# A change to a kernel

A Trainium2 kernel in raw Bass. Each change is traced through the code before it is run; then its result is given, and at the end why.

## The inputs

From the reference program:

~~~python
kernel_name = 'mk_audio_tower_d1_tok_audfeat512_r4_f1a555'
~~~

The reference program's inputs, by name, type and shape:

~~~text
x: float32 [64, 375, 128]
L0_tok_weight: float32 [128, 384]
L0_tok_bias: float32 [128]
L0_attn_Wk: float32 [128, 128]
L0_attn_bk: float32 [128]
L0_attn_Wq: float32 [128, 128]
L0_attn_bq: float32 [128]
L0_attn_Wv: float32 [128, 128]
L0_attn_bv: float32 [128]
L0_attn_Wp: float32 [128, 128]
L0_attn_bp: float32 [128]
L0_ffn_gate_w: float32 [8, 128]
L0_ffn_gate_b: float32 [8]
L0_ffn_sw1: float32 [2, 512, 128]
L0_ffn_sb1: float32 [2, 512]
L0_ffn_sw2: float32 [2, 128, 512]
L0_ffn_sb2: float32 [2, 128]
L0_ffn_rw1: float32 [8, 512, 128]
L0_ffn_rb1: float32 [8, 512]
L0_ffn_rw2: float32 [8, 128, 512]
L0_ffn_rb2: float32 [8, 128]
~~~

## The kernel

This version passes the check below. Parts that the changes do not touch are left out, as marked.

~~~python
from contextlib import ExitStack
import concourse.bass as bass
from concourse import mybir
F32 = mybir.dt.float32
F16 = mybir.dt.float16
BF16 = mybir.dt.bfloat16
I32 = mybir.dt.int32
ALU = mybir.AluOpType
ACT = mybir.ActivationFunctionType
X = mybir.AxisListType.X
ABSMAX = bass.bass_isa.ReduceOp.max
P = 128
B = 64
T = 125
CTX = 3
D = 128
E = 8
NS = 2
NE = E + NS
F = 512
FC = F // P
TOP = 2
EPS = 1e-5
GROUP = 4
NG = B // GROUP
GT = GROUP * T
TILE = 256
SUB = TILE // P
PART_GROUPS = (7, 9)
PART_B = [n * GROUP for n in PART_GROUPS]
PART_TILES = [(n * T * TOP + E * (TILE - 1)) // TILE for n in PART_B]
PART_TILES = [n + n % 2 for n in PART_TILES]
MAXB = max(PART_B)
PTILES = max(PART_TILES)
NTILES = sum(PART_TILES)
SLOTS = NTILES * TILE
MAXT = -(-MAXB * T // TILE)
SJ = B // 2
SJA = 4
WCOLS = NE * F
WGROUPS = 8
WSTEP = WCOLS // WGROUPS
TOPBITS = 0x7F800000
SCATTERS_PER_STEP = 1
ZROWS = 2
EXP_LN_TABLE = 6
GELU_TABLE = 10
LIFT = 2.0 ** 14
LEAST = 2.0 ** -40
def build(nc, d, out):
    x_tok = nc.dram_tensor("x_tok", [B * T, 2 * D], F16).ap()
    x_slots = nc.dram_tensor("x_slots", [SLOTS, 2 * D], F16).ap()
    y_slots = nc.dram_tensor("y_slots", [SLOTS, D], F32).ap()
    with ExitStack() as ctx:
        def sb(name, shape, dt):
            return ctx.enter_context(nc.sbuf_tensor(name, shape, dt))
        def psum(name, shape, dt):
            return ctx.enter_context(nc.psum_tensor(name, shape, dt))
        def sem(name):
            return ctx.enter_context(nc.semaphore(name))
# ... lines 61 to 65 left out
        v_ps, wp_ps = q_ps, qs_ps
        s_ps, t1_ps = xp_ps[:, 0, :], xp_ps[:, 1, :]
        lg_ps = t1_ps
        t2_ps, h_ps = y_ps[:, 0, :], y_ps[:, 1, :]
        pv_ps = t2_ps
        def rank_banks(h):
            n = PART_B[h] * E
            return (t2_ps[0:T, 0:n], t2_ps[0:T, n:2 * n] if h == 0 else h_ps[0:T, 0:n])
        wt = sb("wt", [P, CTX, D], F32)
        wmat = sb("wmat", [P, 6, D], F32)
        rope = sb("rope", [P, 4, T], F32)
        colb = sb("colb", [P, 4], F32)
        rowb = sb("rowb", [P, 5, D], F32)
        gateb = sb("gateb", [P, E], F32)
        ident = sb("ident", [P, P], F32)
        identh = sb("identh", [P, P], F16)
        maskl = sb("maskl", [P, 2, P], BF16)
        tri = sb("tri", [P, 2, P], BF16)
# ... lines 84 to 87 left out
        gatew = sb("gatew", [P, E], F32)
        b1 = sb("b1", [P, NE * FC], F32)
# ... lines 90 to 93 left out
        w32 = sb("w32", [P, 2, WCOLS], F32)
        whi = sb("whi", [P, 2, WCOLS], F16)
        wlo = sb("wlo", [P, 2, WCOLS], F16)
        gsplit = sb("gsplit", [P, 2, E], F16)
        mx = sb("mx", [P, 4], F32)
        mxall = sb("mxall", [P, 4], F32)
        pw = sb("pw", [P, 4], F32)
        up = sb("up", [P, 4], F32)
        down = sb("down", [P, 4], F32)
        yscale = sb("yscale", [P, 1], F32)
        flow = sb("flow", [P, 16 * 512], F32)
        taken = [0]
        def carve(n):
            taken[0] += n
            assert taken[0] <= 16 * 512
            return flow[:, taken[0] - n:taken[0]]
        x_in = carve(CTX * GT).rearrange("p (c n) -> p c n", c=CTX)
        h_all = sb("h_all", [P, B, D], F32)
# ... lines 112 to 116 left out
        ln_t = carve(GT)
        rparts = carve(4 * GT).rearrange("p (a n) -> p a n", a=4)
        q_t = carve(GT)
        k_t = carve(GT)
        v_tok = carve(GROUP * D).rearrange("p (b n) -> p b n", b=GROUP)
        sp = carve(GT)
        wei = carve(GT)
# ... lines 124 to 162 left out
        srow = sb("srow", [P, 2, 2 * D], F16)
        sidx = sb("sidx", [P, 2, TOP], I32)
        gidx = sb("gidx", [P, 2, GROUP, TOP], I32)
        s_setup = sem("setup_loaded")
        s_w32 = sem("weights_loaded")
        s_const = sem("consts_set")
        s_zero = sem("slots_zeroed")
        s_mx = sem("maxima_taken")
        s_mxall = sem("maxima_joined")
        s_scale = sem("scales_chain")
        s_gs = sem("gate_split")
        s_x = sem("x_loaded")
        s_h_mm = sem("h_products")
        s_h = sem("h_stored")
        s_st1a, s_st1, s_ve1, s_rs1, s_ln = (sem(n) for n in ("ln1_stats", "ln1_moments", "ln1_var_eps", "ln1_rstd", "ln1_done"))
        s_t1, s_lnt = sem("ln1_transposed"), sem("ln1_t_stored")
        s_qk, s_rp, s_rope = sem("qk_products"), sem("rope_parts"), sem("rope_done")
        s_v_mm, s_v = sem("v_products"), sem("v_stored")
        s_s, s_abs, s_exp, s_lnp, s_wei = (sem(n) for n in ("scores", "score_abs", "score_exp", "score_log", "weights_done"))
        s_pv, s_att, s_wp, s_hb, s_h2 = (sem(n) for n in ("pv_products", "att_stored", "wp_products", "h_plus_bp", "h2_done"))
        s_st2a, s_st2, s_ve2, s_rs2, s_xn = (sem(n) for n in ("ln2_stats", "ln2_moments", "ln2_var_eps", "ln2_rstd", "ln2_done"))
        s_xhi, s_xlo, s_xtok, s_hb2 = (sem(n) for n in ("x_high", "x_low", "x_tok_stored", "h2_plus_b2"))
        s_t2, s_xt, s_lg_mm, s_lg = (sem(n) for n in ("x_transposed", "x_t_stored", "gate_products", "logits_stored"))
        s_whi, s_wlo = sem("w_high"), sem("w_low")
# ... lines 187 to 199 left out
        s_y_mm, s_ysh = sem("unit_outputs"), sem("shared_added")
# ... lines 201 to 206 left out
        def done(eng, s, n, step=1):
            if isinstance(n, int):
                if n > 0:
                    eng.wait_ge(s, n * step)
            else:
                eng.wait_ge(s, n * step if step != 1 else n)
        def done_apart(eng, s, n, step=1):
            if isinstance(n, int):
                done(eng, s, n, step)
            else:
                value = eng.to_reg(n * step if step != 1 else n)
                eng.wait_ge(s_const, 1)
                eng.wait_ge(s, value)
        def upto(n):
            return min(n, NG) if isinstance(n, int) else n
        def pipeline(eng, stages, midway):
            stages = [(s[0], s[1], s[2] if len(s) > 2 else range(NG)) for s in stages]
            first = min(r.start - lag for _, lag, r in stages)
            last = max(r.stop - 1 - lag for _, lag, r in stages)
            lo = max(-lag for _, lag, _ in stages) + 1
            hi = min(NG - lag for _, lag, _ in stages)
            mid = PART_GROUPS[0] + 1
            def step(i, where):
                for stage, lag, r in stages:
                    if where + lag in r:
                        stage(i + lag)
            for i in range(first, lo):
                step(i, i)
            with eng.Fori(lo, mid - 1) as i:
                step(i, lo)
            step(mid - 1, mid - 1)
            midway()
            with eng.Fori(mid, hi) as i:
                step(i, mid)
            for i in range(hi, last + 1):
                step(i, i)
        N_SETUP = 15
        segments = [("shared", SJA, 0), ("routed", NTILES // 2, 0), ("shared", SJ - SJA, SJA)]
        def run_units(eng, step, unroll=1):
            starts = [sum(pairs for _, pairs, _ in segments[:m]) for m in range(len(segments))]
            total = starts[-1] + segments[-1][1]
            def at(p):
                def pair(k):
                    for (kind, pairs, first), start in zip(segments, starts):
                        if start <= p + k < start + pairs:
                            return kind, p + k - start + first
                    return None, 0
                return pair
            def step_in_loop(kind, i, c, local):
                step(i * unroll + c, lambda k: (kind, i * unroll + (local + k)), i, c)
            p = -2
            for (kind, pairs, first), start in zip(segments, starts):
                while p < start + 2:
                    step(p, at(p), 0, p)
                    p += 1
                turns = (pairs - 4) // unroll
                if turns > 0:
                    with eng.Fori(0, turns) as i:
                        for c in range(start + 2, start + 2 + unroll):
                            step_in_loop(kind, i, c, c - start + first)
                    p += turns * unroll
            while p < total:
                step(p, at(p), 0, p)
                p += 1
        def experts_of(engine, n, lo, hi):
            _, values = nc.values_load_multi_w_load_instructions(
                tile_ex[0:1, bass.ds(n + 2, 1), lo:hi].rearrange("p n k -> p (n k)"), engines=[engine],
                min_val=0, max_val=E - 1,
                skip_runtime_bounds_check_because="a count of passed boundaries between E experts is at most E - 1")
            return values
        @block.sync
        def _(sp_eng):
            eng = sp_eng
            loads = [(wt[:], d["wt"]), (rowb[:], d["rowb"]), (ident[:], d["ident"]), (wmat[:], d["wmat"]),
                     (rope[:], d["rope"]), (colb[:], d["colb"]), (maskl[:], d["maskl"]), (identh[:], d["identh"]),
                     (gateb[:], d["gateb"]), (gatew[:], d["gatew"]), (tri[:], d["tri"]),
                     (counts_const[:], d["counts"]), (b1[:, 0:E * FC], d["rb1"]), (b1[:, E * FC:], d["sb1"]),
                     (b2[:], d["rb2"])]
            assert len(loads) == N_SETUP
            x_d = d["x"]
            def load_x(g):
                done(eng, s_h_mm, g)
                eng.dma_start(x_in, x_d[:, :, bass.ds(g * GT, GT)]).then_inc(s_x, 16)
            def store_x_tok(g):
                done_apart(eng, s_xlo, g + 1)
                eng.dma_start(x_tok[bass.ds(g * GT, GT), :].rearrange("(b t) n -> t b n", t=T),
                              xsplit[0:T].rearrange("p b h n -> p b (h n)")).then_inc(s_xtok, 16)
            for n, (dst, src) in enumerate(loads):
                eng.dma_start(dst, src).then_inc(s_setup, 16)
                if n == 1:
                    load_x(0)
            eng.dma_start(w32[:, 0, 0:E * F], d["rw1"]).then_inc(s_w32, 16)
            eng.dma_start(w32[:, 0, E * F:], d["sw1"]).then_inc(s_w32, 16)
            eng.dma_start(w32[:, 1, 0:E * F], d["rw2"]).then_inc(s_w32, 16)
            eng.dma_start(w32[:, 1, E * F:], d["sw2"]).then_inc(s_w32, 16)
            eng.wait_ge(s_const, 3)
            rows = SLOTS // P // ZROWS
            eng.dma_start(x_slots.rearrange("(p a r) n -> p a (r n)", p=P, a=rows),
# ... lines 305 to 311 left out
            def load_rows(dst, h):
                eng.wait_ge(s_xtok, 16 * sum(PART_GROUPS[:h + 1]))
                b = sum(PART_B[:h])
                eng.dma_start(dst[0:T], x_tok[b * T:(b + PART_B[h]) * T, :].rearrange("(b t) n -> t b n", t=T)
                              ).then_inc(s_rows[h], 16)
# ... lines 317 to 326 left out
            def wait_scattered(h):
                for par in range(2):
                    eng.wait_ge(s_scat[par], 16 * TOP * sum(PART_B[:h + 1]) // 2)
            def load_tile(n, par):
                done_apart(eng, s_xp[par], n)
                eng.dma_start(xr_in[:, par], x_slots[bass.ds((n * 2 + par) * TILE, TILE), :]
                              .rearrange("(s p) n -> p s n", p=P)).then_inc(s_xr[par], 16)
            def store_tile(n, par):
                done_apart(eng, s_yr[par], n + 1)
                eng.dma_start(y_slots[bass.ds((n * 2 + par) * TILE, TILE), :]
                              .rearrange("(s p) n -> p s n", p=P), y_out[:, par]).then_inc(s_yst[par], 16)
# ... lines 338 to 362 left out
        def _(pool):
            eng = pool
            nc.gpsimd.memset(epsc[:, 0], EPS)
            nc.gpsimd.memset(epsc[:, 1], -0.5)
            nc.gpsimd.memset(ones64[:], 1.0).then_inc(s_const, 1)
            nc.gpsimd.memset(zeros[:], 0.0).then_inc(s_const, 2)
            eng.wait_ge(s_const, 3)
            eng.wait_ge(s_mx, 4)
            nc.gpsimd.partition_all_reduce(mxall[:], mx[:], P, ABSMAX).then_inc(s_mxall, 1)
            def rstd1(g):
                done(eng, s_st1, g + 1)
                nc.gpsimd.tensor_tensor(ve1[0:T], mv1[0:T, :, 1], epsc[0:T, 0], ALU.add).then_inc(s_ve1, 1)
                done(eng, s_ve1, g + 1)
                nc.gpsimd.tensor_tensor(rs1[0:T], ve1[0:T], epsc[0:T, 1], ALU.pow).then_inc(s_rs1, 1)
            def add_bp(g):
                done(eng, s_ln, g + 1)
                hg = h_all[0:T, bass.ds(g * GROUP, GROUP), :]
                nc.gpsimd.tensor_tensor(hg, hg, rowb[0:T, 2:3, :].to_broadcast([T, GROUP, D]), ALU.add).then_inc(s_hb, 1)
            def rope_add(g):
                done(eng, s_s, g)
                done(eng, s_rp, g + 1)
                nc.gpsimd.tensor_tensor(q_t, rparts[:, 0], rparts[:, 1], ALU.add)
                nc.gpsimd.tensor_tensor(k_t, rparts[:, 2], rparts[:, 3], ALU.add).then_inc(s_rope, 1)
            def rstd2(g):
                done(eng, s_st2, g + 1)
                nc.gpsimd.tensor_tensor(ve2[0:T], mv2[0:T, :, 1], epsc[0:T, 0], ALU.add).then_inc(s_ve2, 1)
                done(eng, s_ve2, g + 1)
                nc.gpsimd.tensor_tensor(rs2[0:T], ve2[0:T], epsc[0:T, 1], ALU.pow).then_inc(s_rs2, 1)
            def add_b2(g):
                done(eng, s_xn, g + 1)
                hg = h_all[0:T, bass.ds(g * GROUP, GROUP), :]
                nc.gpsimd.tensor_tensor(hg, hg, rowb[0:T, 3:4, :].to_broadcast([T, GROUP, D]), ALU.add).then_inc(s_hb2, 1)
            def scatter(n, part=0):
                rows, b0 = ((rows_a, 0), (rows_b, PART_B[0]))[part]
                for par in range(2):
                    done_apart(eng, s_scat[par], n, 16 * TOP)
                    nc.gpsimd.tensor_copy(sidx[0:T, par], pos[0:T, bass.ds(n * 2 + par, 1), :].rearrange("p b k -> p (b k)")).then_inc(s_stage, 1)
                    nc.gpsimd.tensor_copy(srow[0:T, par].bitcast(F32), rows[0:T, bass.ds(n * 2 + (par - b0), 1), :].rearrange("p b n -> p (b n)").bitcast(F32)).then_inc(s_stage, 1)
                for par in range(2):
                    done_apart(eng, s_stage, n * 2 + (par + 1), 2)
                    for k in range(TOP):
                        nc.gpsimd.indirect_dma_start(
                            x_slots, bass.IndirectOffsetOnAxis(ap=sidx[0:T, par, k:k + 1], axis=0),
                            srow[0:T, par], None).then_inc(s_scat[par], 16)
            def gather(n, par):
                done_apart(eng, s_gat[par], n, 16 * GROUP * TOP)
# ... lines 409 to 417 left out
            def start_scatter():
                eng.wait_ge(s_routed, 1)
                eng.wait_ge(s_zero, 16)
                eng.wait_ge(s_rows[0], 16)
                scatter(0)
            per_step = SCATTERS_PER_STEP
            steps = range(PART_GROUPS[0] + 1, NG + 1)
            def scatter_some(i):
                for m in range(per_step):
                    scatter((i - steps.start) * per_step + (1 + m))
            pipeline(eng, [(rstd2, -1), (rstd1, 2), (add_b2, -1), (rope_add, 1), (add_bp, 2), (scatter_some, 0, steps)], start_scatter)
            with eng.Fori(1 + len(steps) * per_step, PART_B[0] // 2) as n:
                scatter(n)
            eng.wait_ge(s_routed, 2)
            eng.wait_ge(s_rows[1], 16)
            with eng.Fori(PART_B[0] // 2, B // 2) as n:
                scatter(n, 1)
            for par in range(2):
                eng.wait_ge(s_yst[par], 16 * NTILES // 2)
            for par in range(2):
                gather(0, par)
# ... lines 439 to 441 left out
        @block.tensor
        def _(pe):
            eng = pe
            def h_mm(g):
                done(eng, s_h, g)
                done(eng, s_x, g + 1, 16)
                for b in range(GROUP):
                    for c in range(CTX):
                        last = nc.tensor.matmul(h_ps[0:T, b * D:(b + 1) * D], x_in[:, c, b * T:(b + 1) * T], wt[:, c, :],
                                                start=(c == 0), stop=(c == CTX - 1))
                last.then_inc(s_h_mm, 1)
            def t1(g):
                done(eng, s_lg, g - 2)
                done(eng, s_lnt, g)
                done(eng, s_ln, g + 1)
                for b in range(GROUP):
                    last = nc.tensor.transpose(t1_ps[:, b * T:(b + 1) * T], ln[0:T, b, :], ident[0:T, 0:T])
                last.then_inc(s_t1, 1)
            def qk(g):
                done(eng, s_v, g)
                done(eng, s_h2, g - 1)
                done(eng, s_rp, g)
                done(eng, s_lnt, g + 1)
                for n, dst in enumerate((q_ps, qs_ps, k_ps, ks_ps)):
                    last = nc.tensor.matmul(dst[:, 0:GT], wmat[:, n, :], ln_t, start=True, stop=True)
                last.then_inc(s_qk, 1)
            def v_mm(g):
                done(eng, s_rp, g + 1)
                for b in range(GROUP):
                    last = nc.tensor.matmul(v_ps[0:T, b * D:(b + 1) * D], ln_t[:, b * T:(b + 1) * T], wmat[:, 4, :],
                                            start=True, stop=True)
                last.then_inc(s_v_mm, 1)
            def s_mm(g):
                done(eng, s_wei, g)
                done(eng, s_rope, g + 1)
                nc.tensor.matmul(s_ps[0:T, 0:GT], maskl[0:T, 0, 0:T],
                                 maskl[0:T, 1:2, 0:T].to_broadcast([T, GROUP, T]), start=True, stop=False)
                for b in range(GROUP):
                    c = slice(b * T, (b + 1) * T)
                    last = nc.tensor.matmul(s_ps[0:T, c], q_t[:, c], k_t[:, c], start=False, stop=(b == GROUP - 1))
                last.then_inc(s_s, 1)
            def pv(g):
# ... lines 484 to 486 left out
                for b in range(GROUP):
                    c = slice(b * T, (b + 1) * T)
                    last = nc.tensor.matmul(pv_ps[:, c], v_tok[0:T, b, :], wei[0:T, c], start=True, stop=True)
                last.then_inc(s_pv, 1)
            def wp(g):
                done(eng, s_rp, upto(g + 2))
                done(eng, s_att, g + 1)
                for b in range(GROUP):
                    last = nc.tensor.matmul(wp_ps[0:T, b * D:(b + 1) * D], att_t[:, b * T:(b + 1) * T], wmat[:, 5, :],
                                            start=True, stop=True)
                last.then_inc(s_wp, 1)
            t2_h = t2_ps.bitcast(F16)
            def t2(g):
                done(eng, s_att, upto(g + 2))
                done(eng, s_xlo, g + 1)
                for h in range(2):
                    for b in range(GROUP):
                        c = h * 512 + b * P
                        last = nc.tensor.transpose(t2_h[:, c:c + T], xsplit[0:T, b, h, :], identh[0:T, 0:T])
                last.then_inc(s_t2, 1)
# ... lines 507 to 518 left out
            def ranks(h):
                eng.wait_ge(s_chosen, h + 1)
                eng.wait_ge(s_xt, sum(PART_GROUPS[:h + 1]))
                if h == 1:
                    eng.wait_ge(s_h, NG)
                for n, dst in enumerate(rank_banks(h)):
                    last = nc.tensor.matmul(dst, tri[0:T, n, 0:T], chosen[0:T, 0:PART_B[h] * E], start=True, stop=True)
                last.then_inc(s_rank, 1)
                eng.wait_ge(s_rank_read, h + 1)
            eng.wait_ge(s_setup, 16 * N_SETUP)
            pipeline(eng, [(s_mm, 0), (t1, 1), (qk, 1), (pv, 0), (h_mm, 3), (t2, -1), (v_mm, 1), (wp, 0), (lg, -1)], lambda: ranks(0))
            ranks(1)
            w8 = [w[:, :, :].bitcast(mybir.dt.uint8) for w in (whi, wlo)]
            def part(w, k, col, f):
                return w8[w][:, k, bass.ds(col * 2 + f * 2 * P, 2 * P)].bitcast(F16)
# ... lines 534 to 563 left out
            def up_step(u, kind, n, par, expert):
                if kind == "shared":
                    cols = bass.ds(n * 2 * T, 2 * T)
                    unit_up(u, par, xt_all[:, 0, cols], xt_all[:, 1, cols], 2 * T, (E + par) * F)
                if kind == "routed":
                    done(eng, s_xrt[par], n + 1)
                    unit_up(u, par, xr_t[:, par, 0], xr_t[:, par, 1], TILE, expert * F)
            def addresses(kind, k, expert):
                if kind == "routed":
                    for f in range(FC):
                        for w in range(2):
                            pe.lower_ap(part(w, k, expert * F, f))
# ... lines 576 to 610 left out
        def _(act):
            eng = act
            def load_table(table):
                eng.add_instruction(mybir.InstLoadActFuncSet(
                    name=nc.get_next_instruction_name(), engine=mybir.EngineType.Activation, act_func_set_id=table))
            def softplus_abs(g):
                done(eng, s_s, g + 1)
                nc.scalar.activation(sp[0:T], s_ps[0:T, 0:GT], ACT.Abs).then_inc(s_abs, 1)
            def softplus_log(g):
                done(eng, s_abs, g + 1)
                nc.scalar.activation(sp[0:T], sp[0:T], ACT.Exp, scale=-1.0).then_inc(s_exp, 1)
                done(eng, s_exp, g + 1)
                nc.scalar.activation(sp[0:T], sp[0:T], ACT.Ln, bias=1.0).then_inc(s_lnp, 1)
            def ln_t_out(g):
                done(eng, s_v_mm, g)
                done(eng, s_t1, g + 1)
                nc.scalar.activation(ln_t, t1_ps[:, 0:GT], ACT.Copy).then_inc(s_lnt, 1)
            def att_out(g):
                done(eng, s_wp, g)
                done(eng, s_pv, g + 1)
                nc.scalar.activation(att_t, pv_ps[:, 0:GT], ACT.Copy).then_inc(s_att, 1)
            def x_t_out(g):
                done_apart(eng, s_t2, g + 1)
                nc.scalar.activation(
                    xt_all[:, :, bass.ds(g * GT, GT)].rearrange("p h (b t) -> p h b t", b=GROUP),
                    t2_ps.bitcast(F16).rearrange("p (h b t) -> p h b t", h=2, b=GROUP)[:, :, :, 0:T], ACT.Copy).then_inc(s_xt, 1)
            def logits_out(g):
                done_apart(eng, s_lg_mm, g + 1)
                nc.scalar.activation(logits[0:T, bass.ds(g * GROUP, GROUP), :],
                                     lg_ps[0:T, 0:GROUP * E].rearrange("p (b e) -> p b e", e=E), ACT.Copy,
                                     scale=down[0:T, 3:4]).then_inc(s_lg, 1)
            def w_high(g):
                if isinstance(g, int) and g == 0:
                    eng.wait_ge(s_gs, 2)
                for n, scale in ((0, up[:, 0:1]), (1, up[:, 2:3])):
                    c = bass.ds(g * WSTEP, WSTEP)
                    last = nc.scalar.activation(whi[:, n, c], w32[:, n, c], ACT.Copy, scale=scale)
                last.then_inc(s_whi, 1)
            def router_exp(h):
                eng.wait_ge(s_centred, h + 1)
                b, n = sum(PART_B[:h]), PART_B[h]
                nc.scalar.activation(ra_all[0:T, 0:n * E].rearrange("p (b e) -> p b e", e=E), logits[0:T, b:b + n], ACT.Exp).then_inc(s_rexp, 1)
            load_table(EXP_LN_TABLE)
            pipeline(eng, [(softplus_abs, 0), (ln_t_out, 1), (softplus_log, 0), (w_high, 0, range(WGROUPS)), (att_out, 0), (x_t_out, -1), (logits_out, -1)],
                     lambda: router_exp(0))
            router_exp(1)
            def gelu(u, par, n, col):
                done_apart(eng, s_hlo, u - 1)
                for f in range(FC):
                    if f % 2 == 0:
                        done_apart(eng, s_pre[f // 2], u + 1)
                    last = nc.scalar.activation(gel[:, par, f * TILE:f * TILE + n],
                                                pre_ps[:, par, f // 2, (f % 2) * TILE:(f % 2) * TILE + n], ACT.Gelu,
                                                bias=b1[:, bass.ds(col + f, 1)], scale=down[:, 0:1])
                last.then_inc(s_gelu, 1)
            def xr_out(u, n, par):
                done(eng, s_pre[1], u - 1)
                done(eng, s_xp[par], n + 1)
                nc.scalar.activation(xr_t[:, par].rearrange("p h n -> p (h n)"),
                                     xp_ps[:, par, :].bitcast(F16)[:, 0:2 * TILE], ACT.Copy).then_inc(s_xrt[par], 1)
# ... lines 671 to 687 left out
        def _(dve):
            eng = dve
            chain = [0]
            def link(ins):
                chain[0] += 1
                ins.then_inc(s_scale, 1)
                dve.wait_ge(s_scale, chain[0])
            eng.wait_ge(s_setup, 16 * N_SETUP)
            eng.wait_ge(s_w32, 16 * 4)
            for n, src in enumerate((w32[:, 0, :], b1[:], w32[:, 1, :], gatew[:])):
                nc.vector.tensor_reduce(mx[:, n:n + 1], src, X, ALU.max, apply_absolute_value=True).then_inc(s_mx, 1)
            eng.wait_ge(s_mxall, 1)
            link(nc.vector.scalar_tensor_tensor(mxall[:, 1:2], mxall[:, 0:1], float(D), mxall[:, 1:2], ALU.mult, ALU.add))
            link(nc.vector.tensor_scalar(mxall[:], mxall[:], LEAST, None, ALU.max))
            link(nc.vector.tensor_scalar(pw[:].bitcast(I32), mxall[:].bitcast(I32), TOPBITS, None, ALU.bitwise_and))
            link(nc.vector.reciprocal(up[:], pw[:]))
            link(nc.vector.tensor_scalar(up[:], up[:], LIFT, None, ALU.mult))
            link(nc.vector.tensor_scalar(down[:], pw[:], 1.0 / LIFT, None, ALU.mult))
            link(nc.vector.tensor_tensor(yscale[:], down[:, 1:2], down[:, 2:3], ALU.mult))
            link(nc.vector.tensor_tensor(rowb[:, 3, :], rowb[:, 3, :], rowb[:, 4, :], ALU.add))
            nc.vector.tensor_scalar(gsplit[:, 0], gatew[:], up[:, 3:4], None, ALU.mult).then_inc(s_gs, 1)
            eng.wait_ge(s_gs, 1)
            nc.vector.scalar_tensor_tensor(gsplit[:, 1], gatew[:], up[:, 3:4], gsplit[:, 0], ALU.mult, ALU.subtract).then_inc(s_gs, 1)
            def rows(g):
                return h_all[0:T, bass.ds(g * GROUP, GROUP), :]
            def stats(g, st, s_src, s_a):
                done_apart(eng, s_src, g + 1)
                for b in range(GROUP):
                    last = nc.vector.bn_stats(st[0:T, b, :], rows(g)[:, b, :])
                last.then_inc(s_a, 1)
            def moments(g, st, mv, s_a, s_before, s_done):
                done_apart(eng, s_before, g)
                done_apart(eng, s_a, g + 1)
                for b in range(GROUP):
                    last = nc.vector.bn_aggr(mv[0:T, b, :], st[0:T, b, :])
                last.then_inc(s_done, 1)
            def stats1(g):
                done_apart(eng, s_st1, g)
                stats(g, st1, s_h, s_st1a)
            def stats2(g):
                done_apart(eng, s_st2, g)
                stats(g, st2, s_h2, s_st2a)
            def moments1(g):
                moments(g, st1, mv1, s_st1a, s_ln, s_st1)
            def moments2(g):
                moments(g, st2, mv2, s_st2a, s_xn, s_st2)
            def h_out(g):
                done(eng, s_h_mm, g + 1)
                nc.vector.tensor_tensor(rows(g), h_ps[0:T, 0:GROUP * D].rearrange("p (b n) -> p b n", n=D),
                                        rowb[0:T, 0:1, :].to_broadcast([T, GROUP, D]), ALU.add).then_inc(s_h, 1)
            def ln_out(g):
                done(eng, s_t1, g)
                done(eng, s_rs1, g + 1)
                for b in range(GROUP):
                    last = nc.vector.tensor_scalar(ln[0:T, b, :], h_all[0:T, bass.ds(g * GROUP + b, 1), :].rearrange("p b n -> p (b n)"),
                                                   mv1[0:T, b, 0:1], rs1[0:T, b:b + 1], ALU.subtract, ALU.mult)
                last.then_inc(s_ln, 1)
# ... lines 745 to 749 left out
                        rparts[:, n].rearrange("p (b t) -> p b t", t=T), src[:, 0:GT].rearrange("p (b t) -> p b t", t=T),
                        colb[:, n:n + 1], rope[:, n:n + 1, :].to_broadcast([P, GROUP, T]), ALU.add, ALU.mult)
                last.then_inc(s_rp, 1)
            def v_out(g):
                done(eng, s_pv, g)
                done(eng, s_v_mm, g + 1)
                nc.vector.tensor_tensor(v_tok[0:T], v_ps[0:T, 0:GROUP * D].rearrange("p (b n) -> p b n", n=D),
                                        rowb[0:T, 1:2, :].to_broadcast([T, GROUP, D]), ALU.add).then_inc(s_v, 1)
            def weights(g):
                done(eng, s_pv, g)
                done(eng, s_lnp, g + 1)
                nc.vector.scalar_tensor_tensor(wei[0:T], s_ps[0:T, 0:GT], 0.0, sp[0:T], ALU.max, ALU.add).then_inc(s_wei, 1)
            def h2_out(g):
                done(eng, s_hb, g + 1)
                done(eng, s_wp, g + 1)
                nc.vector.tensor_tensor(rows(g), wp_ps[0:T, 0:GROUP * D].rearrange("p (b n) -> p b n", n=D), rows(g),
                                        ALU.add).then_inc(s_h2, 1)
            def x_out(g):
                done(eng, s_xlo, g)
                done(eng, s_rs2, g + 1)
# ... lines 770 to 779 left out
            def w_low(g):
                done(eng, s_whi, g + 1)
                for n, scale in ((0, up[:, 0:1]), (1, up[:, 2:3])):
                    c = bass.ds(g * WSTEP, WSTEP)
                    last = nc.vector.scalar_tensor_tensor(wlo[:, n, c], w32[:, n, c], scale, whi[:, n, c], ALU.mult, ALU.subtract)
                last.then_inc(s_wlo, 1)
            n_r = [0]
            def link_r(ins):
                n_r[0] += 1
                ins.then_inc(s_r, 1)
                dve.wait_ge(s_r, n_r[0])
            def routing(h):
                nb, b0, tiles, t0 = PART_B[h], sum(PART_B[:h]), PART_TILES[h], sum(PART_TILES[:h])
                def over_e(v):
                    return v.rearrange("p (b e) -> p b e", e=1).to_broadcast([T, nb, E])
                def over_b(v):
                    return v.rearrange("p (b e) -> p b e", b=1).to_broadcast([T, nb, E])
                L = logits[0:T, b0:b0 + nb]
                A, C = (v[0:T, 0:nb * E].rearrange("p (b e) -> p b e", e=E) for v in (ra_all, rc_all))
# ... lines 799 to 850 left out
                nc.vector.tensor_copy(pos[0:T, b0:b0 + nb], posf[0:T, 0:nb]).then_inc(s_routed, 1)
                eng.wait_ge(s_routed, h + 1)
            link_r(nc.vector.memset(tile_ex[:], 0))
            pipeline(eng, [(h2_out, -1), (h_out, 2), (stats2, -1), (stats1, 2), (moments2, -1), (moments1, 2),
                           (weights, 0), (x_out, -1), (rope_parts, 1), (ln_out, 2), (v_out, 1),
                           (w_low, 0, range(WGROUPS))], lambda: routing(0))
            routing(1)
            def split(u, par, n):
                g = gel[:, par].rearrange("p (f n) -> p f n", f=FC)[:, :, 0:n]
                done(eng, s_y_mm, u - 1)
                done(eng, s_gelu, u + 1)
                nc.vector.tensor_scalar(hhi[:, par, :, 0:n], g, up[:, 1:2], None, ALU.mult).then_inc(s_hhi, 1)
                done(eng, s_hhi, u + 1)
                nc.vector.scalar_tensor_tensor(hlo[:, par, :, 0:n], g, up[:, 1:2], hhi[:, par, :, 0:n], ALU.mult, ALU.subtract).then_inc(s_hlo, 1)
            def add_shared(u, j):
                done(eng, s_y_mm, u + 1)
                hj = h_all[0:T, bass.ds(j * 2, 2), :]
                nc.vector.scalar_tensor_tensor(hj, y_ps[0:T, :, 0:D], yscale[0:T], hj, ALU.mult, ALU.add).then_inc(s_ysh, 1)
            def tile_output(u, n, par, e):
                done(eng, s_yst[par], n, 16)
                done(eng, s_y_mm, u + 1)
                nc.vector.scalar_tensor_tensor(
                    y_out[:, par], y_ps[:, par, 0:SUB * D].rearrange("p (s n) -> p s n", n=D), yscale[:],
                    b2[:, bass.ds(e, 1), :].to_broadcast([P, SUB, D]), ALU.mult, ALU.add).then_inc(s_yr[par], 1)
# ... lines 875 to 908 left out
def kernel(**inputs):
# ... lines 910 to 913 left out
    def arr(name):
        return np.asarray(inputs[name])
    def cols(v):
        return v.reshape(-1, 1)
    def on_all(v):
        return np.broadcast_to(v, (P,) + v.shape)
# ... lines 920 to 923 left out
    sin = np.repeat(np.sin(angle), 2, axis=0) * np.tile([-1.0, 1.0], D // 2)[:, None]
    q_scale = float(D) ** -0.5
    rope = np.stack([cos * q_scale, sin * q_scale, cos, sin], axis=1).astype(np.float32)
# ... lines 927 to 956 left out
    d = {k: nc.dram_tensor(f"in_{k}", v.shape, mybir.dt.from_np(v.dtype), kind="ExternalInput").ap() for k, v in arrays.items()}
    out = nc.dram_tensor("out", [B, T, D], F32, kind="ExternalOutput").ap()
# ... lines 959 to 962 left out
~~~

## The check

Each version is built for the chip and then run in the instruction-level simulator with its race detector on. The run must end, and the outputs must be finite and agree with the reference within bounds. A version can fail by a data race, a semaphore race, a deadlock, NaN or inf, wrong values, a read of memory that it has not written, or a refusal by the build. The simulator fills memory that was never written with NaN and refuses most reads of bytes that still belong to an earlier tile.

## Change 1, to the kernel above

~~~diff
--- before.py
+++ after.py
@@ -42,6 +42,7 @@
 WSTEP = WCOLS // WGROUPS
 TOPBITS = 0x7F800000
 SCATTERS_PER_STEP = 1
+BPARTS = 3
 ZROWS = 2
 EXP_LN_TABLE = 6
 GELU_TABLE = 10
@@ -76,6 +77,8 @@
         rope = sb("rope", [P, 4, T], F32)
         colb = sb("colb", [P, 4], F32)
         rowb = sb("rowb", [P, 5, D], F32)
+        bias = sb("bias", [BPARTS, 3, D], BF16)
+        onesh = sb("onesh", [BPARTS, P], BF16)
         gateb = sb("gateb", [P, E], F32)
         ident = sb("ident", [P, P], F32)
         identh = sb("identh", [P, P], F16)
@@ -117,6 +120,8 @@
         ln_t = carve(GT)
         rparts = carve(4 * GT).rearrange("p (a n) -> p a n", a=4)
         q_t = carve(GT)
+        bias_parts = rparts.rearrange("p a n -> p (a n)")[0:BPARTS, 0:12 * D].rearrange("p (k r n) -> p k r n", k=4, r=3)
+        part16 = q_t[0:BPARTS, 0:3 * D // 2].bitcast(BF16).rearrange("p (r n) -> p r n", r=3)
         k_t = carve(GT)
         v_tok = carve(GROUP * D).rearrange("p (b n) -> p b n", b=GROUP)
         sp = carve(GT)
@@ -163,7 +168,8 @@
         srow = sb("srow", [P, 2, 2 * D], F16)
         sidx = sb("sidx", [P, 2, TOP], I32)
         gidx = sb("gidx", [P, 2, GROUP, TOP], I32)
-        s_setup = sem("setup_loaded")
+        s_first, s_setup = sem("first_setup_loaded"), sem("setup_loaded")
+        s_bias_chain, s_bias = sem("bias_chain"), sem("bias_parts_done")
         s_w32 = sem("weights_loaded")
         s_const = sem("consts_set")
         s_zero = sem("slots_zeroed")
@@ -179,7 +185,7 @@
         s_qk, s_rp, s_rope = sem("qk_products"), sem("rope_parts"), sem("rope_done")
         s_v_mm, s_v = sem("v_products"), sem("v_stored")
         s_s, s_abs, s_exp, s_lnp, s_wei = (sem(n) for n in ("scores", "score_abs", "score_exp", "score_log", "weights_done"))
-        s_pv, s_att, s_wp, s_hb, s_h2 = (sem(n) for n in ("pv_products", "att_stored", "wp_products", "h_plus_bp", "h2_done"))
+        s_pv, s_att, s_wp, s_h2 = (sem(n) for n in ("pv_products", "att_stored", "wp_products", "h2_done"))
         s_st2a, s_st2, s_ve2, s_rs2, s_xn = (sem(n) for n in ("ln2_stats", "ln2_moments", "ln2_var_eps", "ln2_rstd", "ln2_done"))
         s_xhi, s_xlo, s_xtok, s_hb2 = (sem(n) for n in ("x_high", "x_low", "x_tok_stored", "h2_plus_b2"))
         s_t2, s_xt, s_lg_mm, s_lg = (sem(n) for n in ("x_transposed", "x_t_stored", "gate_products", "logits_stored"))
@@ -240,7 +246,7 @@
                 step(i, mid)
             for i in range(hi, last + 1):
                 step(i, i)
-        N_SETUP = 15
+        N_FIRST, N_SETUP = 3, 12
         segments = [("shared", SJA, 0), ("routed", NTILES // 2, 0), ("shared", SJ - SJA, SJA)]
         def run_units(eng, step, unroll=1):
             starts = [sum(pairs for _, pairs, _ in segments[:m]) for m in range(len(segments))]
@@ -277,12 +283,12 @@
         @block.sync
         def _(sp_eng):
             eng = sp_eng
-            loads = [(wt[:], d["wt"]), (rowb[:], d["rowb"]), (ident[:], d["ident"]), (wmat[:], d["wmat"]),
-                     (rope[:], d["rope"]), (colb[:], d["colb"]), (maskl[:], d["maskl"]), (identh[:], d["identh"]),
-                     (gateb[:], d["gateb"]), (gatew[:], d["gatew"]), (tri[:], d["tri"]),
+            first_loads = [(wt[:], d["wt"]), (rowb[:], d["rowb"]), (ident[:], d["ident"])]
+            loads = [(wmat[:], d["wmat"]), (rope[:], d["rope"]), (colb[:], d["colb"]), (maskl[:], d["maskl"]),
+                     (identh[:], d["identh"]), (gateb[:], d["gateb"]), (gatew[:], d["gatew"]), (tri[:], d["tri"]),
                      (counts_const[:], d["counts"]), (b1[:, 0:E * FC], d["rb1"]), (b1[:, E * FC:], d["sb1"]),
                      (b2[:], d["rb2"])]
-            assert len(loads) == N_SETUP
+            assert len(first_loads) == N_FIRST and len(loads) == N_SETUP
             x_d = d["x"]
             def load_x(g):
                 done(eng, s_h_mm, g)
@@ -291,10 +297,11 @@
                 done_apart(eng, s_xlo, g + 1)
                 eng.dma_start(x_tok[bass.ds(g * GT, GT), :].rearrange("(b t) n -> t b n", t=T),
                               xsplit[0:T].rearrange("p b h n -> p b (h n)")).then_inc(s_xtok, 16)
-            for n, (dst, src) in enumerate(loads):
+            for dst, src in first_loads:
+                eng.dma_start(dst, src).then_inc(s_first, 16)
+            load_x(0)
+            for dst, src in loads:
                 eng.dma_start(dst, src).then_inc(s_setup, 16)
-                if n == 1:
-                    load_x(0)
             eng.dma_start(w32[:, 0, 0:E * F], d["rw1"]).then_inc(s_w32, 16)
             eng.dma_start(w32[:, 0, E * F:], d["sw1"]).then_inc(s_w32, 16)
             eng.dma_start(w32[:, 1, 0:E * F], d["rw2"]).then_inc(s_w32, 16)
@@ -364,20 +371,18 @@
             eng = pool
             nc.gpsimd.memset(epsc[:, 0], EPS)
             nc.gpsimd.memset(epsc[:, 1], -0.5)
+            nc.gpsimd.memset(onesh[:], 1.0)
             nc.gpsimd.memset(ones64[:], 1.0).then_inc(s_const, 1)
             nc.gpsimd.memset(zeros[:], 0.0).then_inc(s_const, 2)
             eng.wait_ge(s_const, 3)
-            eng.wait_ge(s_mx, 4)
-            nc.gpsimd.partition_all_reduce(mxall[:], mx[:], P, ABSMAX).then_inc(s_mxall, 1)
+            def join_maxima(g):
+                eng.wait_ge(s_mx, 4)
+                nc.gpsimd.partition_all_reduce(mxall[:], mx[:], P, ABSMAX).then_inc(s_mxall, 1)
             def rstd1(g):
                 done(eng, s_st1, g + 1)
                 nc.gpsimd.tensor_tensor(ve1[0:T], mv1[0:T, :, 1], epsc[0:T, 0], ALU.add).then_inc(s_ve1, 1)
                 done(eng, s_ve1, g + 1)
                 nc.gpsimd.tensor_tensor(rs1[0:T], ve1[0:T], epsc[0:T, 1], ALU.pow).then_inc(s_rs1, 1)
-            def add_bp(g):
-                done(eng, s_ln, g + 1)
-                hg = h_all[0:T, bass.ds(g * GROUP, GROUP), :]
-                nc.gpsimd.tensor_tensor(hg, hg, rowb[0:T, 2:3, :].to_broadcast([T, GROUP, D]), ALU.add).then_inc(s_hb, 1)
             def rope_add(g):
                 done(eng, s_s, g)
                 done(eng, s_rp, g + 1)
@@ -389,7 +394,6 @@
                 done(eng, s_ve2, g + 1)
                 nc.gpsimd.tensor_tensor(rs2[0:T], ve2[0:T], epsc[0:T, 1], ALU.pow).then_inc(s_rs2, 1)
             def add_b2(g):
-                done(eng, s_xn, g + 1)
                 hg = h_all[0:T, bass.ds(g * GROUP, GROUP), :]
                 nc.gpsimd.tensor_tensor(hg, hg, rowb[0:T, 3:4, :].to_broadcast([T, GROUP, D]), ALU.add).then_inc(s_hb2, 1)
             def scatter(n, part=0):
@@ -398,7 +402,6 @@
                     done_apart(eng, s_scat[par], n, 16 * TOP)
                     nc.gpsimd.tensor_copy(sidx[0:T, par], pos[0:T, bass.ds(n * 2 + par, 1), :].rearrange("p b k -> p (b k)")).then_inc(s_stage, 1)
                     nc.gpsimd.tensor_copy(srow[0:T, par].bitcast(F32), rows[0:T, bass.ds(n * 2 + (par - b0), 1), :].rearrange("p b n -> p (b n)").bitcast(F32)).then_inc(s_stage, 1)
-                for par in range(2):
                     done_apart(eng, s_stage, n * 2 + (par + 1), 2)
                     for k in range(TOP):
                         nc.gpsimd.indirect_dma_start(
@@ -425,13 +428,16 @@
             def scatter_some(i):
                 for m in range(per_step):
                     scatter((i - steps.start) * per_step + (1 + m))
-            pipeline(eng, [(rstd2, -1), (rstd1, 2), (add_b2, -1), (rope_add, 1), (add_bp, 2), (scatter_some, 0, steps)], start_scatter)
+            pipeline(eng, [(rstd2, -1), (rstd1, 2), (rope_add, 1), (join_maxima, 1, range(1)), (scatter_some, 0, steps)], start_scatter)
             with eng.Fori(1 + len(steps) * per_step, PART_B[0] // 2) as n:
                 scatter(n)
             eng.wait_ge(s_routed, 2)
             eng.wait_ge(s_rows[1], 16)
             with eng.Fori(PART_B[0] // 2, B // 2) as n:
                 scatter(n, 1)
+            eng.wait_ge(s_ysh, SJA)
+            with eng.Fori(0, NG) as g:
+                add_b2(g)
             for par in range(2):
                 eng.wait_ge(s_yst[par], 16 * NTILES // 2)
             for par in range(2):
@@ -442,18 +448,27 @@
         @block.tensor
         def _(pe):
             eng = pe
+            def add_bias(bank, n):
+                nc.tensor.matmul(bank[0:T, 0:GROUP * D], onesh[:, 0:T], bias[:, n:n + 1, :].to_broadcast([BPARTS, GROUP, D]),
+                                 start=True, stop=False)
             def h_mm(g):
                 done(eng, s_h, g)
                 done(eng, s_x, g + 1, 16)
+                if isinstance(g, int) and g == 0:
+                    eng.wait_ge(s_first, 16 * N_FIRST)
+                    eng.wait_ge(s_bias, 1)
+                add_bias(h_ps, 0)
                 for b in range(GROUP):
                     for c in range(CTX):
                         last = nc.tensor.matmul(h_ps[0:T, b * D:(b + 1) * D], x_in[:, c, b * T:(b + 1) * T], wt[:, c, :],
-                                                start=(c == 0), stop=(c == CTX - 1))
+                                                start=False, stop=(c == CTX - 1 and b == GROUP - 1))
                 last.then_inc(s_h_mm, 1)
             def t1(g):
                 done(eng, s_lg, g - 2)
                 done(eng, s_lnt, g)
                 done(eng, s_ln, g + 1)
+                if isinstance(g, int) and g == 0:
+                    eng.wait_ge(s_setup, 16 * N_SETUP)
                 for b in range(GROUP):
                     last = nc.tensor.transpose(t1_ps[:, b * T:(b + 1) * T], ln[0:T, b, :], ident[0:T, 0:T])
                 last.then_inc(s_t1, 1)
@@ -467,9 +482,10 @@
                 last.then_inc(s_qk, 1)
             def v_mm(g):
                 done(eng, s_rp, g + 1)
+                add_bias(v_ps, 1)
                 for b in range(GROUP):
                     last = nc.tensor.matmul(v_ps[0:T, b * D:(b + 1) * D], ln_t[:, b * T:(b + 1) * T], wmat[:, 4, :],
-                                            start=True, stop=True)
+                                            start=False, stop=(b == GROUP - 1))
                 last.then_inc(s_v_mm, 1)
             def s_mm(g):
                 done(eng, s_wei, g)
@@ -491,9 +507,10 @@
             def wp(g):
                 done(eng, s_rp, upto(g + 2))
                 done(eng, s_att, g + 1)
+                add_bias(wp_ps, 2)
                 for b in range(GROUP):
                     last = nc.tensor.matmul(wp_ps[0:T, b * D:(b + 1) * D], att_t[:, b * T:(b + 1) * T], wmat[:, 5, :],
-                                            start=True, stop=True)
+                                            start=False, stop=(b == GROUP - 1))
                 last.then_inc(s_wp, 1)
             t2_h = t2_ps.bitcast(F16)
             def t2(g):
@@ -525,7 +542,6 @@
                     last = nc.tensor.matmul(dst, tri[0:T, n, 0:T], chosen[0:T, 0:PART_B[h] * E], start=True, stop=True)
                 last.then_inc(s_rank, 1)
                 eng.wait_ge(s_rank_read, h + 1)
-            eng.wait_ge(s_setup, 16 * N_SETUP)
             pipeline(eng, [(s_mm, 0), (t1, 1), (qk, 1), (pv, 0), (h_mm, 3), (t2, -1), (v_mm, 1), (wp, 0), (lg, -1)], lambda: ranks(0))
             ranks(1)
             w8 = [w[:, :, :].bitcast(mybir.dt.uint8) for w in (whi, wlo)]
@@ -629,6 +645,14 @@
                 done(eng, s_wp, g)
                 done(eng, s_pv, g + 1)
                 nc.scalar.activation(att_t, pv_ps[:, 0:GT], ACT.Copy).then_inc(s_att, 1)
+            def h_out(g):
+                done_apart(eng, s_h_mm, g + 1)
+                nc.scalar.activation(h_all[0:T, bass.ds(g * GROUP, GROUP), :],
+                                     h_ps[0:T, 0:GROUP * D].rearrange("p (b n) -> p b n", n=D), ACT.Copy).then_inc(s_h, 1)
+            def v_out(g):
+                done(eng, s_pv, g)
+                done(eng, s_v_mm, g + 1)
+                nc.scalar.activation(v_tok[0:T], v_ps[0:T, 0:GROUP * D].rearrange("p (b n) -> p b n", n=D), ACT.Copy).then_inc(s_v, 1)
             def x_t_out(g):
                 done_apart(eng, s_t2, g + 1)
                 nc.scalar.activation(
@@ -651,7 +675,8 @@
                 b, n = sum(PART_B[:h]), PART_B[h]
                 nc.scalar.activation(ra_all[0:T, 0:n * E].rearrange("p (b e) -> p b e", e=E), logits[0:T, b:b + n], ACT.Exp).then_inc(s_rexp, 1)
             load_table(EXP_LN_TABLE)
-            pipeline(eng, [(softplus_abs, 0), (ln_t_out, 1), (softplus_log, 0), (w_high, 0, range(WGROUPS)), (att_out, 0), (x_t_out, -1), (logits_out, -1)],
+            pipeline(eng, [(softplus_abs, 0), (ln_t_out, 1), (softplus_log, 0), (w_high, 0, range(WGROUPS)), (att_out, 0), (h_out, 3),
+                           (x_t_out, -1), (v_out, 1), (logits_out, -1)],
                      lambda: router_exp(0))
             router_exp(1)
             def gelu(u, par, n, col):
@@ -692,22 +717,39 @@
                 chain[0] += 1
                 ins.then_inc(s_scale, 1)
                 dve.wait_ge(s_scale, chain[0])
-            eng.wait_ge(s_setup, 16 * N_SETUP)
-            eng.wait_ge(s_w32, 16 * 4)
-            for n, src in enumerate((w32[:, 0, :], b1[:], w32[:, 1, :], gatew[:])):
-                nc.vector.tensor_reduce(mx[:, n:n + 1], src, X, ALU.max, apply_absolute_value=True).then_inc(s_mx, 1)
-            eng.wait_ge(s_mxall, 1)
-            link(nc.vector.scalar_tensor_tensor(mxall[:, 1:2], mxall[:, 0:1], float(D), mxall[:, 1:2], ALU.mult, ALU.add))
-            link(nc.vector.tensor_scalar(mxall[:], mxall[:], LEAST, None, ALU.max))
-            link(nc.vector.tensor_scalar(pw[:].bitcast(I32), mxall[:].bitcast(I32), TOPBITS, None, ALU.bitwise_and))
-            link(nc.vector.reciprocal(up[:], pw[:]))
-            link(nc.vector.tensor_scalar(up[:], up[:], LIFT, None, ALU.mult))
-            link(nc.vector.tensor_scalar(down[:], pw[:], 1.0 / LIFT, None, ALU.mult))
-            link(nc.vector.tensor_tensor(yscale[:], down[:, 1:2], down[:, 2:3], ALU.mult))
-            link(nc.vector.tensor_tensor(rowb[:, 3, :], rowb[:, 3, :], rowb[:, 4, :], ALU.add))
-            nc.vector.tensor_scalar(gsplit[:, 0], gatew[:], up[:, 3:4], None, ALU.mult).then_inc(s_gs, 1)
-            eng.wait_ge(s_gs, 1)
-            nc.vector.scalar_tensor_tensor(gsplit[:, 1], gatew[:], up[:, 3:4], gsplit[:, 0], ALU.mult, ALU.subtract).then_inc(s_gs, 1)
+            eng.wait_ge(s_first, 16 * N_FIRST)
+            n_b = [0]
+            def link_b(ins):
+                n_b[0] += 1
+                ins.then_inc(s_bias_chain, 1)
+                dve.wait_ge(s_bias_chain, n_b[0])
+            rest = bias_parts[:, 3]
+            link_b(nc.vector.tensor_copy(rest, rowb[0:BPARTS, 0:3, :]))
+            for k in range(BPARTS):
+                link_b(nc.vector.tensor_copy(part16[:], rest))
+                link_b(nc.vector.tensor_copy(bias_parts[:, k], part16[:]))
+                link_b(nc.vector.tensor_tensor(rest, rest, bias_parts[:, k], ALU.subtract))
+            link_b(nc.vector.tensor_scalar(rest, bias_parts[:, 0], ident[0:BPARTS, 0:1], None, ALU.mult))
+            link_b(nc.vector.scalar_tensor_tensor(rest, bias_parts[:, 1], ident[0:BPARTS, 1:2], rest, ALU.mult, ALU.add))
+            link_b(nc.vector.scalar_tensor_tensor(rest, bias_parts[:, 2], ident[0:BPARTS, 2:3], rest, ALU.mult, ALU.add))
+            nc.vector.tensor_copy(bias[:], rest).then_inc(s_bias, 1)
+            def scales(g):
+                eng.wait_ge(s_setup, 16 * N_SETUP)
+                eng.wait_ge(s_w32, 16 * 4)
+                for n, src in enumerate((w32[:, 0, :], b1[:], w32[:, 1, :], gatew[:])):
+                    nc.vector.tensor_reduce(mx[:, n:n + 1], src, X, ALU.max, apply_absolute_value=True).then_inc(s_mx, 1)
+                eng.wait_ge(s_mxall, 1)
+                link(nc.vector.scalar_tensor_tensor(mxall[:, 1:2], mxall[:, 0:1], float(D), mxall[:, 1:2], ALU.mult, ALU.add))
+                link(nc.vector.tensor_scalar(mxall[:], mxall[:], LEAST, None, ALU.max))
+                link(nc.vector.tensor_scalar(pw[:].bitcast(I32), mxall[:].bitcast(I32), TOPBITS, None, ALU.bitwise_and))
+                link(nc.vector.reciprocal(up[:], pw[:]))
+                link(nc.vector.tensor_scalar(up[:], up[:], LIFT, None, ALU.mult))
+                link(nc.vector.tensor_scalar(down[:], pw[:], 1.0 / LIFT, None, ALU.mult))
+                link(nc.vector.tensor_tensor(yscale[:], down[:, 1:2], down[:, 2:3], ALU.mult))
+                link(nc.vector.tensor_tensor(rowb[:, 3, :], rowb[:, 3, :], rowb[:, 4, :], ALU.add))
+                nc.vector.tensor_scalar(gsplit[:, 0], gatew[:], up[:, 3:4], None, ALU.mult).then_inc(s_gs, 1)
+                eng.wait_ge(s_gs, 1)
+                nc.vector.scalar_tensor_tensor(gsplit[:, 1], gatew[:], up[:, 3:4], gsplit[:, 0], ALU.mult, ALU.subtract).then_inc(s_gs, 1)
             def rows(g):
                 return h_all[0:T, bass.ds(g * GROUP, GROUP), :]
             def stats(g, st, s_src, s_a):
@@ -731,10 +773,6 @@
                 moments(g, st1, mv1, s_st1a, s_ln, s_st1)
             def moments2(g):
                 moments(g, st2, mv2, s_st2a, s_xn, s_st2)
-            def h_out(g):
-                done(eng, s_h_mm, g + 1)
-                nc.vector.tensor_tensor(rows(g), h_ps[0:T, 0:GROUP * D].rearrange("p (b n) -> p b n", n=D),
-                                        rowb[0:T, 0:1, :].to_broadcast([T, GROUP, D]), ALU.add).then_inc(s_h, 1)
             def ln_out(g):
                 done(eng, s_t1, g)
                 done(eng, s_rs1, g + 1)
@@ -750,17 +788,12 @@
                         rparts[:, n].rearrange("p (b t) -> p b t", t=T), src[:, 0:GT].rearrange("p (b t) -> p b t", t=T),
                         colb[:, n:n + 1], rope[:, n:n + 1, :].to_broadcast([P, GROUP, T]), ALU.add, ALU.mult)
                 last.then_inc(s_rp, 1)
-            def v_out(g):
-                done(eng, s_pv, g)
-                done(eng, s_v_mm, g + 1)
-                nc.vector.tensor_tensor(v_tok[0:T], v_ps[0:T, 0:GROUP * D].rearrange("p (b n) -> p b n", n=D),
-                                        rowb[0:T, 1:2, :].to_broadcast([T, GROUP, D]), ALU.add).then_inc(s_v, 1)
             def weights(g):
                 done(eng, s_pv, g)
                 done(eng, s_lnp, g + 1)
                 nc.vector.scalar_tensor_tensor(wei[0:T], s_ps[0:T, 0:GT], 0.0, sp[0:T], ALU.max, ALU.add).then_inc(s_wei, 1)
             def h2_out(g):
-                done(eng, s_hb, g + 1)
+                done(eng, s_ln, g + 1)
                 done(eng, s_wp, g + 1)
                 nc.vector.tensor_tensor(rows(g), wp_ps[0:T, 0:GROUP * D].rearrange("p (b n) -> p b n", n=D), rows(g),
                                         ALU.add).then_inc(s_h2, 1)
@@ -851,8 +884,8 @@
                 nc.vector.tensor_copy(pos[0:T, b0:b0 + nb], posf[0:T, 0:nb]).then_inc(s_routed, 1)
                 eng.wait_ge(s_routed, h + 1)
             link_r(nc.vector.memset(tile_ex[:], 0))
-            pipeline(eng, [(h2_out, -1), (h_out, 2), (stats2, -1), (stats1, 2), (moments2, -1), (moments1, 2),
-                           (weights, 0), (x_out, -1), (rope_parts, 1), (ln_out, 2), (v_out, 1),
+            pipeline(eng, [(h2_out, -1), (stats1, 2), (stats2, -1), (moments1, 2), (moments2, -1),
+                           (weights, 0), (x_out, -1), (rope_parts, 1), (ln_out, 2), (scales, 1, range(1)),
                            (w_low, 0, range(WGROUPS))], lambda: routing(0))
             routing(1)
             def split(u, par, n):
@@ -863,6 +896,8 @@
                 done(eng, s_hhi, u + 1)
                 nc.vector.scalar_tensor_tensor(hlo[:, par, :, 0:n], g, up[:, 1:2], hhi[:, par, :, 0:n], ALU.mult, ALU.subtract).then_inc(s_hlo, 1)
             def add_shared(u, j):
+                if isinstance(j, int) and j == SJA:
+                    eng.wait_ge(s_hb2, NG)
                 done(eng, s_y_mm, u + 1)
                 hj = h_all[0:T, bass.ds(j * 2, 2), :]
                 nc.vector.scalar_tensor_tensor(hj, y_ps[0:T, :, 0:D], yscale[0:T], hj, ALU.mult, ALU.add).then_inc(s_ysh, 1)
~~~

### Trace

1. The diff in order.
 - New constant `BPARTS = 3`; new SBUF tensors `bias` [3,3,128] BF16 and `onesh` [3,128] BF16.
 - `bias_parts` views the first 1536 columns of `rparts`; `part16` views the first 192 columns of `q_t`; both on partitions 0-2.
 - Semaphores: `s_first`, `s_bias_chain`, `s_bias` added; `s_hb` removed; `N_SETUP` goes from 15 to 12, with `N_FIRST = 3`.
 - sync: `wt`, `rowb`, `ident` count on `s_first`; `load_x(0)` follows them; the other 12 loads count on `s_setup`.
 - Pool: `onesh` memset added; the maxima join becomes stage `join_maxima`; `add_bp` removed; `add_b2` moved after the scatters; the two `par` loops of `scatter` merged.
 - PE: `add_bias` opens the groups in `h_ps`, `v_ps`, `wp_ps`; the wait on `s_setup` moves from the top into `t1(0)`; `h_mm(0)` waits on `s_first` and `s_bias`.
 - ACT: gains `h_out` and `v_out`.
 - DVE: a bias split chain is added; the scale chain becomes stage `scales`; `h_out` and `v_out` leave; `h2_out` waits on `s_ln`; `add_shared` waits on `s_hb2` at `j == SJA`.

2. Shapes of the new views. `rparts` has 4*500 = 2000 columns, and 12*128 = 1536 fits. `q_t[0:3, 0:192]` as BF16 is 384 = 3*128. The new tensors take 768 + 256 bytes a partition, which is small growth.

3. Do the scratch views collide with their later owners? `rope_parts(0)` on DVE, as its role at (1) in the pipeline shows, follows the PE's `s_qk`, which follows `h_mm(0)`, which has `eng.wait_ge(s_bias, 1)`. The last reader of `rest` is the instruction that increments `s_bias`. `rope_add(0)` writes `q_t` only after `done(eng, s_rp, g + 1)`. Both are ordered.

4. The split's arithmetic. `rest` starts as rows 0-2 of `rowb`, the same on each partition. Three rounds take a bf16 part and subtract it, each step linked by `s_bias_chain`. Then `ident[0:3, k:k+1]` is 1 on partition k only, so partition k keeps part k. The matmul with ones over 3 partitions adds the three parts. The indices 0, 1, 2 in `add_bias` match the old uses of `rowb` rows 0 (h), 1 (v), 2 (bp). The values hold.

5. Accumulation. `add_bias` writes 4*128 = 512 fp32 columns, one whole bank, with `start=True`. The following products use `start=False`, so they add where the bits are set. The Trainium skill's PSUM page says that a first matmul clears the bits of the bank over the quadrants it writes, then sets those of its columns. Every later column in `h_ps`, `v_ps` and `wp_ps` was covered on the same 125 partitions. In `h_mm` the sum over c and the bias is therefore complete.

6. Who writes the operands of the first `add_bias` before PE reads them? The PE's pipeline runs from `first = -3`, so its first stage is `h_mm(0)` with an integer g. Its waits in full: `done(eng, s_h, 0)` emits nothing; `done(eng, s_x, 1, 16)` waits for 16; then `s_first` for 48 and `s_bias` for 1. The moving operand `bias` is written by the DVE copy that increments `s_bias`: closed. `x_in` and `wt` come by `s_x` and `s_first`: closed.

7. The stationary operand `onesh` is written by `nc.gpsimd.memset(onesh[:], 1.0)` on Pool, which carries no increment. The next Pool memset that does is `ones64`, on `s_const`. Is `s_const` observed by PE, directly or through another engine, before `h_mm(0)`?
 - Directly: the four waits above do not include it, and `done` never waits on `s_const`; only `done_apart` with a register does.
 - Through DVE: before `s_bias` the DVE waits on `s_first` and its own `s_bias_chain` only. No `s_const`.
 - Through sync: the first loads and `load_x(0)` are issued before `eng.wait_ge(s_const, 3)`, and `load_x(0)` calls `done(eng, s_h_mm, 0)`, which is empty. No `s_const`.
 - Through the old code's path: PE once began after `s_setup` only, and read nothing written by Pool there, so no wait was inherited.
 Hence the Pool write of `onesh` and the PE read in the first matmul have no ordering chain. The overview page of the Trainium skill says that engines synchronize only through semaphores. In time the memset would most likely land well before the DMAs finish, but no edge says so. This is an unordered write and read of `onesh`.

8. Does a later read repair it? Later `add_bias` calls may gain order through Pool's `s_rs1` and the DVE's `s_ln`, but `h_mm(0)` runs at step -3, before any wait on `s_ln`, so the first pair stays open.

9. Setup waits that moved. `wmat` is read by `qk(0)` after `t1(0)`, which waits for 16*12 on `s_setup`. `rope` and `colb` are read after `s_qk`, so that wait covers them. The DVE's `scales` waits on `s_setup` itself.

10. A deadlock at step -1? DVE: `stats1(1)`, `moments1(1)`, `rope_parts(0)`, `ln_out(1)`, `scales(0)`. Pool: `rstd1(1)`, `rope_add(0)`, `join_maxima`. PE: `t1(0)`, `qk(0)`, `h_mm(2)`, `v_mm(0)`. ACT: `ln_t_out(0)`, `h_out(2)`, `v_out(0)`. `scales` waits on `s_mxall`, whose Pool predecessors need `s_st1` 2 and `s_rp` 1, both already given by DVE. `w_high(0)` at step 0 needs `s_gs` 2, given in step -1. No cycle appears. A middle step i has `v_out(i+1)` after `x_t_out(i-1)`, and PE has `v_mm(i+1)` after `t2(i-1)`: the same order.

11. `h_out` on ACT: `stats1(g)` waits on `s_h` g + 1, and `h_mm(g + 1)` waits on `s_h` too, so bank `h_ps` is handed over. `h2_out` then follows `ln_out` on `s_ln`.

12. `scatter` merged: for n = 0, par 0 raises `s_stage` to 2 and waits 2; par 1 to 4 and waits 4. In general 4n+2 and 4n+4. Fine. `add_b2`: Pool waits `s_ysh` 4 after all of the scatters; the DVE reaches shared pair 4 only after the routed segment, and waits `s_hb2` 16 = NG. That pair of waits separates the two writers of `h_all`. Parts of `dve_step` are left out, so its lag is not judged.

13. Ranking. The read of `onesh` in step 7 is met at the first PE instruction and does not depend on schedule as an ordering defect: every chain into `h_mm(0)` was listed and none passes through `s_const`. Nothing else found is open. The forecast is a reported data race between Pool's memset of `onesh` and the PE's first bias matmul, even though the values would probably come out right.

Verdict before the run: it fails with a data race (chance of passing: 10 in 100).

### Result

The version failed with a data race.

~~~text
RaceCondition: Single-core race (core 0)
READ(onesh) without proper synchronization with prior op WRITE(onesh) which is Pool instruction #7, but this READ is only synchronized with Pool instructions through #4.
Prior Instruction I-334 :  PL Memset out=[dt.bfloat16@onesh_set:[[128, 3], [1, 128]]] mode=Const constant=16256 
Current Instruction I-915 :  PE Matmult wait:S[bias_parts_done]>=1 out=[dt.float32@y_ps_set+512:[[1024, 125], [1, 512]]] in=[dt.bfloat16@bias_set:[[384, 3], [0, 4], [1, 128]], dt.bfloat16@onesh_set:[[128, 3], [1, 125]]] start_tensor_calc=True stop_tensor_calc=False tile_size=(32, 128) tile_position=(0, 0) 
~~~

## Trying a fix

Step 7 found this fault. The message names Pool instruction #7, the memset of `onesh` (I-334), and the PE matmul I-915, which waits on `bias_parts_done` and is synchronized with Pool only through #4. A repair must supply an edge from Pool; `s_const`, first raised after that memset, supplies it in `h_mm`.

~~~diff
--- before.py
+++ after.py
@@ -458,4 +458,5 @@
                     eng.wait_ge(s_first, 16 * N_FIRST)
                     eng.wait_ge(s_bias, 1)
+                    eng.wait_ge(s_const, 1)
                 add_bias(h_ps, 0)
                 for b in range(GROUP):
~~~

The increment of `ones64` follows the `onesh` memset in Pool's order, so count 1 covers it before PE's first matmul and all later ones. The increment by 2 from `zeros` comes after the counted one, so the wait does not race. Pool waits for nothing before these memsets, so no deadlock is added. The main risk is a second fault that this one hid, likely around the moved `add_b2` and the left-out unit steps. Chance of passing: 81 in 100.

The patched version passed the check.

The run confirms that one wait for a count of 1 on `s_const` closes the fault; the patched version was not run on a chip. The patch cures it: the wait stands once, ahead of PE's first matmul, and keeps every part of the change. PE can no longer start before the `ones64` memset is done. A wait on `s_const` in the DVE before it raises `s_bias` would order the pair as well.

## Why change 1 failed

A write and a read on two engines need a semaphore path from one to the other; the overview page of the Trainium skill says that engines synchronize only through semaphores. Before the change the printed `h_mm(0)` read only operands brought by DMA, so it needed no path from Pool. A chip is exposed as well: a matmul that ran early would read stale `onesh` bytes, though the DMA waits make that unlikely in time (not run).

The trace in hindsight. Step 7 decided it, by listing the waits ahead of `h_mm(0)` and following each to its source; step 8 rightly adds that no wait on `s_ln` comes in time for the first group.

The failing run says nothing of the deadlock, accumulation and `add_b2` questions of steps 10, 5 and 12. The patched version adds only one line and passes, so the check finds no fault in them, the left-out lines of `dve_step` included.

To carry over. When a change gives an engine a new operand that a compute instruction of another engine writes, list each wait before the first read and follow each to its source; one must lead back, directly or through other engines, to an increment on completion of that write or of a later compute instruction on the same engine, or to an increment on or after an explicit drain of that engine.
